# A change to a kernel

A Trainium2 kernel in raw Bass. Each change is traced through the code before it is run; then its result is given, and at the end why.

## The inputs

From the reference program:

~~~python
kernel_name = 'mk_cond_resid_d4_seqx_r8_7f0c8b'
~~~

The reference program's inputs, by name, type and shape:

~~~text
x: float32 [32, 32, 256]
itok_B_0_7: int32 [32]
itok_Bx257_0_4111: int32 [32, 257]
itok_B_37_3939: int32 [32]
itok_B_1_198: int32 [32]
itok_B_0_6: int32 [32]
L0_cond_weights: float32 [8, 32, 32]
L1_cond_Wq: float32 [256, 256]
L1_cond_Wk: float32 [128, 256]
L1_cond_Wv: float32 [128, 256]
L1_cond_Wo: float32 [256, 256]
L1_cond_q_norm_scale: float32 [32]
L1_cond_k_norm_scale: float32 [32]
L1_cond_k_blocks: float32 [4112, 4, 16, 32]
L1_cond_v_blocks: float32 [4112, 4, 16, 32]
L2_cond_weights: float32 [200, 32, 32]
L3_cond_W: float32 [256, 256]
L3_cond_A: float32 [8, 16, 256]
L3_cond_Bm: float32 [8, 256, 16]
L3_cond_scalings: float32 [8]
~~~

## The kernel

This version passes the check below. Parts that the changes do not touch are left out, as marked.

~~~python
import concourse.bass as bass
from concourse import mybir
from contextlib import ExitStack
F32 = mybir.dt.float32
I32 = mybir.dt.int32
U32 = mybir.dt.uint32
ALU = mybir.AluOpType
ACT = mybir.ActivationFunctionType
AX_X = mybir.AxisListType.X
P = 128
B, T, D = 32, 32, 256
G, HPG, HD = 4, 2, 32
H = G * HPG
BLOCK, NBLK, NPHYS = 16, 257, 4112
WINDOW = 128
SCALE = 256.0 ** -0.5
EPS = 1e-6
NT = B * T // P
BPT = P // T
NS = WINDOW // BLOCK + 3
NW = 3
SP_ = NS * BLOCK
CH = (96, 80)
NU = NW * B
GB = 8
NG = B // GB
PG = 12 * GB
NR = NS * GB
NO = (NS - NW) * GB
KVW = 2 * G * HD
BIG = 1e30
PI = 3.1415925
TWO_PI = (6.28125, 0.0019350051879882812, 3.019916050561733e-07)
MAGIC = 12582912.0
_C = [("ident", 128), ("ones", 128), ("u1", NU), ("j0", NU), ("invf", 16), ("s8", NG + 1), ("b257", NG + 1), ("own", NG), ("t", 1),
      ("j1", NT), ("aid", 1), ("halfpi", 1)]
C_AT, NC_ = {}, 0
for _n, _w in _C:
    C_AT[_n] = (NC_, _w)
    NC_ += _w
_I = [("kvtok", NT), ("kvrow", NG + 1), ("kvb", B), ("subj", NT), ("cond", NT), ("adapt", B), ("row", NT)]
I_AT, NI_ = {}, 0
for _n, _w in _I:
    I_AT[_n] = (NI_, _w)
    NI_ += _w
NPOS = NT + NG + 1 + B
NMASK = WINDOW // BLOCK + 1
NA = BLOCK - 1 + T
HT = NT // 2
MR = 12
PR = 3
def program(nc, x, ints, consts, fdata, table, masks, kv, w0, w2, wqkv, wo, w3, ball, out):
    kv_new = nc.dram_tensor("kv_new", (NU, BLOCK * KVW), F32, kind="Internal").ap()
    v_win = nc.dram_tensor("v_win", (NG, NS, BLOCK, GB, P), F32, kind="Internal").ap()
    x_rows = x.rearrange("(i p) f -> p i f", p=P)
    out_rows = out.rearrange("(i p) f -> p i f", p=P)
    ctx = ExitStack()
    with ctx:
        def sb(name, shape, dt=F32):
            return ctx.enter_context(nc.sbuf_tensor(name, shape, dt))
        def pb(name, shape, dt=F32):
            return ctx.enter_context(nc.psum_tensor(name, shape, dt))
        def sem(name):
            return ctx.enter_context(nc.semaphore(name))
        cst = sb("cst", [P, NC_])
        ii = sb("ii", [P, NI_], I32)
        fd = sb("fd", [P, 65])
        xs = sb("xs", [P, NT, D])
        wqkv_sb = sb("wqkv_sb", [P, 2, 512])
        wo_sb = sb("wo_sb", [P, HPG, D])
        w3_sb = sb("w3_sb", [P, 2, 384])
        ball_sb = sb("ball_sb", [P, D])
        win = sb("win", [PG, NG, BLOCK * KVW])
        KT = sb("KT", [P, 2, GB, NS, BLOCK])
        qT = sb("qT", [P, B, HPG, T])
        mask = sb("mask", [P, MR, SP_])
        w0bd = sb("w0bd", [P, NT, P])
        w2bd = sb("w2bd", [P, NT, P])
        x0T = sb("x0T", [P, NT, 2, P])
        q = sb("q", [P, NT, H * HD])
        kvn = sb("kvn", [P, NT, KVW])
# ... lines 82 to 89 left out
        CC = sb("CC", [P, NT, 4, 16])
        SS = sb("SS", [P, NT, 4, 16])
# ... lines 92 to 100 left out
        tbk = sb("tbk", [PG, NG], I32)
# ... lines 102 to 104 left out
        iov = sb("iov", [PG, NG], I32)
# ... lines 106 to 111 left out
        mx = sb("mx", [P, B, 2])
        nmx = sb("nmx", [P, B, 2])
        ssum = sb("ssum", [P, B, 2])
        rs = sb("rs", [P, B, 2])
        V = sb("V", [CH[0], 2, 2, GB, P])
        own = V[:, :, :, :, :].rearrange("p a c b f -> p (a c b f)")
        scratch = KT[:, :, :, :, :].rearrange("p a b s o -> p (a b s o)")
        m_a, m_b, m_c = (scratch[:, k * NT * NU:(k + 1) * NT * NU].rearrange("p (i u) -> p i u", u=NU)
                         for k in range(3))
        sm = sb("sm", [P, 2, 2, SP_])
        pr = sb("pr", [P, PR, 2, SP_])
        PT = sb("PT", [CH[0], 2, 2, 2, P])
        oT = sb("oT", [P, 2, HPG, P])
        x1 = sb("x1", [P, 2, D])
        x2T = sb("x2T", [P, 2, 2, P])
        xaT = sb("xaT", [P, 2, P])
        res = sb("res", [P, 2, D])
        def C(name):
            a, w = C_AT[name]
            return cst[:, a:a + w]
        def I(name):
            a, w = I_AT[name]
            return ii[:, a:a + w]
        ident = C("ident")
        ps = [pb(f"ps{i}", [P, 512]) for i in range(8)]
        PS_S, PS_P, PS_W, PS_Q, PS_O, PS_X, PS_Y = (0, 1), 2, 3, 4, 5, 6, 7
        names = ("ints consts fdata wqkv wo w3 ball tab pre it rep repp im tbz i0 i2 own tbk row cand pch trig sin rope idx "
                 "w0bd w2bd w3i x0p x0s kvp kve qp qe xtp xte sqs ss rt rot qtp qte wp we wev vst "
                 "scp smx nm ex rc pn ptp pte ob oe x1p x1e x2p x2e xap xae yp ye dch").split()
        S = {n: sem("s_" + n) for n in names}
        win_sem = [sem(f"s_win_{i}") for i in range(NG)]
        w0_sem = [sem(f"s_w0_{i}") for i in range(NT)]
        w2_sem = [sem(f"s_w2_{i}") for i in range(NT)]
        ov_sem = [sem(f"s_ov_{i}") for i in range(NG)]
# ... lines 146 to 152 left out
        LAG_P, LAG_O = 2, 3
        def tail_tile(n, stage):
            m = n - LAG_O - stage
            return m // BPT if m >= 0 and m % BPT == BPT - 1 and m < B else None
        STEPS = B + LAG_O + 6
        WF = BLOCK // 4
        def window_fill_at(n):
            first = 1 if n < GB else GB - WF
            f = (n // GB + 1) * WF + n % GB - first
            return f if first <= n % GB < first + WF and n < B and f < NG * WF else None
        def window_bank(f):
            return (PS_W, PS_Q, PS_X, PS_Y)[f] if f < WF else PS_W
        X_FIRST = 4
        X_AT = {0: (4,), 2: (5, 6, 7)}
        Q_AT = {3: 4, 4: 5, 5: 6, 6: 7}
        def u_row(a, n=NT, m=NU):
            return a.unsqueeze(1).broadcast_to([P, n, m])
        def u_col(a, n=NT, m=NU):
            return a.unsqueeze(2).broadcast_to([P, n, m])
        off_b = fa[:, 1, NT + NG + 1:NPOS]
        @block.sync
        def _(sp):
# ... lines 175 to 177 left out
                tiles = slice(HT * half, HT * half + HT)
                sp.dma_start(xs[:, tiles, :], x_rows[:, tiles, :]).then_inc(x_sem[half], 16)
            sp.wait_ge(S["own"], 16)
            sp.dma_start(kv_new, own).then_inc(S["pre"], 16)
            for g in range(NG):
                sp.wait_ge(ov_sem[g], 16)
                rows = win[:, g, :].rearrange("p (o c) -> p o c", c=KVW)[:, :, P:KVW]
                for s in range(NS):
                    sp.dma_start(v_win[g, s].rearrange("o b f -> b o f"), rows[GB * s:GB * s + GB])\
                        .then_inc(S["vst"], 16)
                sp.wait_ge(S["vst"], 16 * NS * (g + 1))
                if g >= 2:
                    sp.wait_ge(S["ob"], GB * (g - 1))
                v_rows = v_win[g].rearrange("s o b f -> (s o) (b f)")
                for c in range(2):
                    sp.dma_start(V[0:CH[c], g % 2, c, :, :].rearrange("p b f -> p (b f)"),
                                 v_rows[c * CH[0]:c * CH[0] + CH[c], :]).then_inc(v_sem[g], 16)
        @block.gpsimd
        def _(pool):
            def gather(dst, src, idx, s, **kw):
                pool.indirect_dma_start(out=dst, out_offset=None, in_=src,
                                        in_offset=bass.IndirectOffsetOnAxis(ap=idx, axis=0), **kw).then_inc(s, 16)
            def load_mask(b):
                if b >= MR:
                    pool.wait_ge(S["smx"], 2 * (b - MR + 1))
                gather(mask[:, b % MR, :], masks, im[:, b:b + 1], mask_sem[b % MR])
            def load_mix(wbd, w, idx, i, sems):
                gather(wbd[:, i, :], w, idx[:, i:i + 1], sems[i])
            def load_table(g):
                gather(tb[:, g:g + 1], table, it[0:PG, g:g + 1], tabown if g == NG else S["tab"],
                       bounds_check=B * NBLK - 1, oob_is_err=False)
            def load_window(g):
                gather(win[:, g, :], kv, tbk[:, g:g + 1], win_sem[g], bounds_check=NPHYS - 1, oob_is_err=False)
            placed = [0]
            def order(ins):
                placed[0] += 1
                ins.then_inc(S["pch"], 1)
                pool.wait_ge(S["pch"], placed[0])
            nc.gpsimd.memset(tb[:, :], 2 * NPHYS).then_inc(S["tbz"], 1)
            pool.wait_ge(S["i0"], 1)
            for i in range(2):
                load_mix(w0bd, w0, i0, i, w0_sem)
            pool.wait_ge(S["it"], 1)
            pool.wait_ge(S["tbz"], 1)
            load_table(NG)
            for i in range(2, 4):
                load_mix(w0bd, w0, i0, i, w0_sem)
            for g in range(NG):
                load_table(g)
            pool.wait_ge(tabown, 16)
            gather(own, kv, tb[:, NG:NG + 1], S["own"], bounds_check=NPHYS - 1, oob_is_err=False)
            for i in range(4, NT):
                load_mix(w0bd, w0, i0, i, w0_sem)
            pool.wait_ge(S["row"], 3)
            order(nc.gpsimd.tensor_tensor(tj[:, :].rearrange("p (k b) -> p k b", k=NW),
                                 C("j0").rearrange("p (k b) -> p k b", k=NW),
# ... lines 234 to 237 left out
            nc.gpsimd.tensor_tensor(m_b[:, :, 2 * B:NU], m_b[:, :, 2 * B:NU], m_c[:, :, 2 * B:NU], ALU.mult)\
                .then_inc(S["cand"], 1)
            pool.wait_ge(S["im"], 1)
            for b in range(2):
                load_mask(b)
            pool.wait_ge(S["tbk"], 1)
            load_window(0)
            for b in range(2, 4):
                load_mask(b)
            load_window(1)
            for b in range(4, 6):
                load_mask(b)
            pool.wait_ge(S["idx"], 1)
            pool.wait_ge(S["pre"], 16)
            for i in range(NT):
                pool.wait_ge(S["kve"], i + 1)
                pool.wait_ge(S["rot"], i // HT + 1)
                pool.indirect_dma_start(
                    out=kv_new.rearrange("u (o c) -> (u o) c", o=BLOCK),
                    out_offset=bass.IndirectOffsetOnAxis(ap=isc[:, i:i + 1], axis=0),
                    in_=kvn[:, i, :], in_offset=None,
                    bounds_check=NU * BLOCK - 1, oob_is_err=False).then_inc(sc_sem, 16)
            pool.wait_ge(sc_sem, 16 * NT)
            def overlay(g):
                pool.wait_ge(win_sem[g], 16)
                gather(win[:, g, :], kv_new, iov[:, g:g + 1], ov_sem[g], bounds_check=NU - 1, oob_is_err=False)
            overlay(0)
            overlay(1)
            for b in range(6, MR):
                load_mask(b)
            for i in range(4):
                load_mix(w2bd, w2, i2, i, w2_sem)
            pool.wait_ge(v_sem[0], 32)
            load_window(2)
            load_window(3)
            load_mix(w2bd, w2, i2, 4, w2_sem)
            load_mix(w2bd, w2, i2, 5, w2_sem)
            overlay(2)
            for b in range(MR, MR + 4):
                load_mask(b)
            overlay(3)
            load_mix(w2bd, w2, i2, 6, w2_sem)
            load_mix(w2bd, w2, i2, 7, w2_sem)
            for b in range(MR + 4, B):
                load_mask(b)
        def acopy(dst, src):
            return nc.scalar.activation(dst, src, ACT.Copy)
        def window_out(f, copy):
            g, o = f // WF, 4 * (f % WF)
            engine = nc.scalar if copy is acopy else nc.vector
            engine.wait_ge(S["wp"], f + 1)
            copy(KT[:, g % 2, :, :, o:o + 4].rearrange("p b s o -> p o s b"),
                 ps[window_bank(f)][:, 0:4 * NR].rearrange("p (o s b) -> p o s b", o=4, b=GB))\
                .then_inc(S["we" if copy is acopy else "wev"], 1)
        def part(n):
            return (G if n < 2 else H), n % 2
        @block.scalar
        def _(act):
            act.dma_start(wqkv_sb[:, :, :], wqkv).then_inc(S["wqkv"], 16)
            act.dma_start(fd[:, :], fdata).then_inc(S["fdata"], 16)
            act.wait_ge(S["trig"], 1)
            nc.scalar.activation(sinT[:, :, :], sinT[:, :, :], ACT.Sin).then_inc(S["sin"], 1)
            nc.scalar.activation(cosT[:, :, :], cosT[:, :, :], ACT.Sin, bias=C("halfpi"), scale=-1.0)\
                .then_inc(S["sin"], 1)
            act.dma_start(wo_sb[:, :, :], wo).then_inc(S["wo"], 16)
            act.dma_start(w3_sb[:, :, :], w3).then_inc(S["w3"], 16)
            act.dma_start(ball_sb[:, :], ball).then_inc(S["ball"], 16)
            def x0T_out(i):
                act.wait_ge(S["x0p"], i + 1)
                acopy(x0T[:, i, :, :].rearrange("p a b -> p (a b)"), ps[i % 2][:, 0:256]).then_inc(S["x0s"], 1)
            def squares(n):
                nh, half = part(n)
                tiles = slice(HT * half, HT * half + HT)
                if n >= 1:
                    act.wait_ge(S["ss"], n)
                src = kvn if n < 2 else q
                act.wait_ge(S["kve" if n < 2 else "qe"], HT * (half + 1))
                nc.scalar.activation(sq[:, :, 0:nh * HD], src[:, tiles, 0:nh * HD], ACT.Square).then_inc(S["sqs"], 1)
            def root(n):
                nh, _half = part(n)
                act.wait_ge(S["ss"], n + 1)
                nc.scalar.activation(st[:, 1, 0:nh * HT], st[:, 0, 0:nh * HT], ACT.Sqrt).then_inc(S["rt"], 1)
            def q_raw(i):
                act.wait_ge(S["qp"], i + 1)
                acopy(q[:, i, :], ps[4 + i % 2][:, 0:256]).then_inc(S["qe"], 1)
            def x0_out(i):
                act.wait_ge(S["xtp"], i + 1)
                acopy(xs[:, i, :], ps[6 + i % 2][:, 0:256]).then_inc(S["xte"], 1)
            x0T_out(0)
            for i in range(NT):
                if i == HT:
                    x0T_out(i)
                if i + 1 not in (HT, NT):
                    x0T_out(i + 1)
                act.wait_ge(S["kvp"], i + 1)
                acopy(kvn[:, i, :], ps[2 + i % 2][:, 0:KVW]).then_inc(S["kve"], 1)
                if i == HT - 1:
                    squares(0)
# ... lines 336 to 339 left out
            root(1)
            squares(2)
            for i in range(HT, NT):
                q_raw(i)
            root(2)
            squares(3)
            for i in range(X_FIRST):
                x0_out(i)
            for f in (0, 1):
                window_out(f, acopy)
            root(3)
            for n in range(STEPS):
                if (i := tail_tile(n, 5)) is not None:
                    act.wait_ge(S["yp"], i + 1)
                    if i >= 2:
                        act.wait_ge(out_sem[i % 2], 16 * (i // 2))
                    acopy(res[:, i % 2, :], ps[PS_Y][:, 0:256]).then_inc(S["ye"], 1)
                    act.wait_ge(S["ye"], i + 1)
                    act.dma_start(out_rows[:, i, :], res[:, i % 2, :]).then_inc(out_sem[i % 2], 16)
                m = n - LAG_P
                if 0 <= m < B:
                    act.wait_ge(S["ptp"], m + 1)
                    if m >= 2:
                        act.wait_ge(S["ob"], m - 1)
                    for c in range(2):
                        last = acopy(PT[0:CH[c], m % 2, c, :, :].rearrange("p b c -> p (b c)"),
                                     ps[PS_P][0:CH[c], 256 * c:256 * c + 256])
                    last.then_inc(S["pte"], 1)
                for i in X_AT.get(n, ()):
                    x0_out(i)
                if (f := window_fill_at(n)) is not None:
                    window_out(f, acopy)
                if n < B:
                    act.wait_ge(S["nm"], n + 1)
                    if n >= PR:
                        act.wait_ge(S["ptp"], n - PR + 1)
                    for p in range(2):
                        nc.scalar.activation(pr[:, n % PR, p, :], sm[:, n % 2, p, :], ACT.Exp,
                                             bias=nmx[:, n, p:p + 1], scale=SCALE,
                                             accum_out=ssum[:, n, p:p + 1]).then_inc(S["ex"], 1)
            for j in range(2):
                act.wait_ge(out_sem[j], 16 * NT // 2)
        @block.vector
        def _(dve):
            chain = [0]
            def link(ins):
                chain[0] += 1
                ins.then_inc(S["dch"], 1)
                dve.wait_ge(S["dch"], chain[0])
            v = nc.vector
            dve.wait_ge(S["ints"], 16)
            v.scalar_tensor_tensor(out=i0[:, :], in0=I("subj"), scalar=float(P), in1=I("row"), op0=ALU.mult,
                                   op1=ALU.add).then_inc(S["i0"], 1)
# ... lines 393 to 399 left out
            off_tok = fa[:, 1, 0:NT]
            dve.wait_ge(S["consts"], 16)
            link(v.tensor_tensor(fr[:, 0, :], slot_row, C("s8"), ALU.add))
            link(v.tensor_scalar(fr[:, 0, :], fr[:, 0, :], 0.0, float(NBLK - 1), ALU.max, ALU.min))
# ... lines 404 to 423 left out
            def mixing(wbd, sems, i, name):
                dve.wait_ge(sems[i], 16)
                v.tensor_tensor(wbd[:, i, :], wbd[:, i, :], ident, ALU.add).then_inc(S[name], 1)
            for i in range(HT):
                mixing(w0bd, w0_sem, i, "w0bd")
# ... lines 429 to 446 left out
            def rope(n, stages=range(6)):
                nh, half = part(n)
                w = nh * HD
                tiles = slice(HT * half, HT * half + HT)
                s = [st[:, k, 0:nh * HT] for k in range(8)]
                a = 2 if n < 2 else 0
                def heads(t):
                    return t.rearrange("p i (h d) -> p i h d", d=HD)
                def table(t):
                    return t[:, tiles, a:a + 2, :].rearrange("p i a d -> p i (a d)").unsqueeze(2)\
                        .broadcast_to([P, HT, nh, HD])
                raw = heads((kvn if n < 2 else q)[:, tiles, 0:w])
                y, tc, tsn = heads(yn[:, :, 0:w]), heads(tc_[:, :, 0:w]), heads(ts_[:, :, 0:w])
                for stage in stages:
                    if stage == 0:
                        dve.wait_ge(S["sqs"], n + 1)
                        link(v.tensor_reduce(s[2].rearrange("p (i h) -> p i h", h=nh), heads(sq[:, :, 0:w]), AX_X,
                                             ALU.add))
                        v.tensor_scalar(s[0], s[2], 1.0 / HD, EPS, ALU.mult, ALU.add).then_inc(S["ss"], 1)
                    elif stage == 1:
                        v.tensor_tensor(tc, raw, table(CC), ALU.mult)
                    elif stage == 2:
                        link(v.tensor_tensor(tsn, raw, table(SS), ALU.mult))
                    elif stage == 3:
                        v.tensor_tensor(y[:, :, :, 0:16], tc[:, :, :, 0:16], tsn[:, :, :, 16:32], ALU.subtract)
                        v.tensor_tensor(y[:, :, :, 16:32], tc[:, :, :, 16:32], tsn[:, :, :, 0:16], ALU.add)
                    elif stage == 4:
                        dve.wait_ge(S["rt"], n + 1)
                        link(v.reciprocal(s[3], s[1]))
                        link(v.tensor_tensor(s[4], s[3], s[3], ALU.mult))
                        link(v.tensor_tensor(s[5], s[4], s[0], ALU.mult))
                        link(v.tensor_scalar(s[6], s[5], -0.5, 1.5, ALU.mult, ALU.add))
                        link(v.tensor_tensor(s[7], s[3], s[6], ALU.mult))
                    else:
                        v.tensor_tensor(raw, y, s[7].rearrange("p (i h) -> p i h", h=nh).unsqueeze(3)
                                        .broadcast_to([P, HT, nh, HD]), ALU.mult).then_inc(S["rot"], 1)
            def spread(k, src):
                v.tensor_scalar(rep[:, k, :], ident[0:NU, 0:NU], src, None, ALU.mult).then_inc(S["rep"], 1)
            def spread_out(k):
                dve.wait_ge(S["repp"], k + 1)
                link(v.tensor_copy(wr[:, k, :], ps[7][:, P * k:P * k + NU]))
            dve.wait_ge(tabown, 16)
            dve.wait_ge(S["tab"], 16 * NG)
            link(v.tensor_copy(tbf[:, :], tb[:, :]))
            v.tensor_tensor(tbk[:, :], tbf[:, 0:NG], C("own")[0:PG], ALU.add).then_inc(S["tbk"], 1)
            spread(0, tbf[:, NG:NG + 1])
            spread_out(0)
# ... lines 494 to 504 left out
                mixing(w0bd, w0_sem, i, "w0bd")
# ... lines 506 to 518 left out
            blk_tok, rep_tok = tw[:, 0, 0, :], tw[:, 0, 1, :]
            dve.wait_ge(S["cand"], 2)
            link(v.tensor_tensor(m_a[:, :, :], u_row(wr[:, 0, :]), u_col(blk_tok), ALU.is_equal))
            link(v.tensor_tensor(m_b[:, :, :], m_b[:, :, :], m_a[:, :, :], ALU.mult))
            link(v.tensor_reduce(tk[:, 5, :], m_b[:, :, :], AX_X, ALU.max))
            link(v.tensor_tensor(tk[:, 6, :], tk[:, 5, :], C("j1"), ALU.is_gt))
            link(v.scalar_tensor_tensor(out=tk[:, 7, :], in0=rep_tok, scalar=float(BLOCK), in1=tk[:, 4, :],
                                        op0=ALU.mult, op1=ALU.add))
            link(v.scalar_tensor_tensor(out=tk[:, 7, :], in0=tk[:, 6, :], scalar=65536.0, in1=tk[:, 7, :],
                                        op0=ALU.mult, op1=ALU.add))
            v.tensor_scalar(isc[:, :], tk[:, 7, :], -float(BLOCK), None, ALU.add).then_inc(S["idx"], 1)
            def q_out(i, bank):
                dve.wait_ge(S["qtp"], i + 1)
                v.tensor_copy(qT[:, BPT * i:BPT * i + BPT, :, :].rearrange("p b h t -> p h b t"),
                              ps[bank][:, 0:256].rearrange("p (h b t) -> p h b t", h=HPG, b=BPT))\
                    .then_inc(S["qte"], 1)
            for n in range(1, 3):
                rope(n)
            for i in range(HT):
                q_out(i, i % 2)
            rope(3, range(3))
            for f in (2, 3):
                window_out(f, v.tensor_copy)
            dve.wait_ge(S["w3"], 16)
            for c in range(2):
                v.tensor_tensor(w3_sb[:, c, c * P:(c + 1) * P], w3_sb[:, c, c * P:(c + 1) * P], ident, ALU.add)\
                    .then_inc(S["w3i"], 1)
            for n in range(STEPS):
                if (i := tail_tile(n, 1)) is not None:
                    dve.wait_ge(S["ob"], BPT * (i + 1))
                    v.tensor_copy(oT[:, i % 2, :, :].rearrange("p h (b t) -> p b h t", b=BPT),
                                  ps[PS_O][:, 0:256].rearrange("p (b h t) -> p b h t", b=BPT, h=HPG))\
                        .then_inc(S["oe"], 1)
                if (i := tail_tile(n, 2)) is not None:
                    dve.wait_ge(S["x1p"], i + 1)
                    v.tensor_tensor(x1[:, i % 2, :], ps[PS_X][:, 0:256], xs[:, i, :], ALU.add).then_inc(S["x1e"], 1)
                if (i := tail_tile(n, 3)) is not None:
                    dve.wait_ge(S["x2p"], i + 1)
                    v.tensor_copy(x2T[:, i % 2, :, :].rearrange("p a b -> p (a b)"), ps[PS_X][:, 256:512])\
                        .then_inc(S["x2e"], 1)
                if (i := tail_tile(n, 4)) is not None:
                    dve.wait_ge(S["xap"], i + 1)
                    v.tensor_tensor(xaT[:, i % 2, :].rearrange("p (b t) -> p b t", b=BPT),
                                    ps[PS_X][:, 0:P].rearrange("p (b t) -> p b t", b=BPT),
                                    m3[:, BPT * i:BPT * i + BPT].unsqueeze(2).broadcast_to([P, BPT, T]),
                                    ALU.mult).then_inc(S["xae"], 1)
                if n < B:
                    dve.wait_ge(S["scp"], n + 1)
                    dve.wait_ge(mask_sem[n % MR], 16 * (n // MR + 1))
                    if n >= 2:
                        dve.wait_ge(S["ex"], 2 * (n - 1))
                    for p in range(2):
                        v.tensor_tensor_reduce(
                            out=sm[:, n % 2, p, :], in0=ps[PS_S[p]][:, 0:SP_], in1=mask[:, n % MR, :],
                            scale=1.0, scalar=-3e38, op0=ALU.add, op1=ALU.max, accum_out=mx[:, n, p:p + 1])\
                            .then_inc(S["smx"], 1)
                    dve.wait_ge(S["smx"], 2 * (n + 1))
                    v.tensor_scalar(nmx[:, n, :], mx[:, n, :], -SCALE, None, ALU.mult).then_inc(S["nm"], 1)
                m = n - 1
                if 0 <= m < B:
                    dve.wait_ge(S["ex"], 2 * (m + 1))
                    v.reciprocal(rs[:, m, :], ssum[:, m, :]).then_inc(S["rc"], 1)
                    dve.wait_ge(S["rc"], m + 1)
                    v.tensor_tensor(pr[:, m % PR, :, :], pr[:, m % PR, :, :],
                                    rs[:, m, :].unsqueeze(2).broadcast_to([P, 2, SP_]), ALU.mult)\
                        .then_inc(S["pn"], 1)
                if n in (0, 1, 2):
                    rope(3, [n + 3])
                if n in Q_AT:
                    q_out(Q_AT[n], PS_Q)
                if n >= 6 and n % BPT == 2 and n // BPT <= NT:
                    mixing(w2bd, w2_sem, n // BPT - 1, "w2bd")
        @block.tensor
        def _(pe):
            mm = nc.tensor.matmul
            pe.wait_ge(S["consts"], 16)
            def replicate(k):
                pe.wait_ge(S["rep"], k + 1)
                mm(ps[7][:, P * k:P * k + NU], C("ones")[0:NU, :], rep[:, k, :], start=True, stop=True)\
                    .then_inc(S["repp"], 1)
            def x0(i):
                if i % HT == 0:
                    pe.wait_ge(x_sem[i // HT], 16)
                pe.wait_ge(S["w0bd"], i + 1)
                if i >= 2:
                    pe.wait_ge(S["x0s"], i - 1)
                for c in range(2):
                    last = mm(ps[i % 2][:, c * P:(c + 1) * P], xs[:, i, c * P:(c + 1) * P], w0bd[:, i, :],
                              start=True, stop=True)
                last.then_inc(S["x0p"], 1)
            def project(i, bank, cols, done):
                for c in range(2):
                    last = mm(ps[bank][:, 0:256], x0T[:, i, c, :], wqkv_sb[:, c, cols:cols + 256], start=(c == 0),
                              stop=(c == 1))
                last.then_inc(S[done], 1)
            x0(0)
            pe.wait_ge(S["wqkv"], 16)
            for i in range(NT):
                if i == HT:
                    x0(i)
                if i + 1 not in (HT, NT):
                    x0(i + 1)
                pe.wait_ge(S["x0s"], i + 1)
                if i >= 2:
                    pe.wait_ge(S["kve"], i - 1)
                project(i, 2 + i % 2, 256, "kvp")
                if i == 1:
# ... lines 626 to 628 left out
            for i in range(NT):
                if i >= 2:
                    pe.wait_ge(S["qe"], i - 1)
                project(i, 4 + i % 2, 0, "qp")
            def q_transpose(i, bank):
                pe.wait_ge(S["rot"], 3 + i // HT)
                for h in range(HPG):
                    last = nc.tensor.transpose(ps[bank][:, h * P:(h + 1) * P], q[:, i, h * P:(h + 1) * P], ident)
                last.then_inc(S["qtp"], 1)
            for i in range(HT):
                if i >= 2:
                    pe.wait_ge(S["qte"], i - 1)
                q_transpose(i, i % 2)
            def residual(i):
                if i == 1:
                    pe.wait_ge(S["idx"], 1)
                if i >= 2:
                    pe.wait_ge(S["xte"], i - 1)
                mm(ps[6 + i % 2][:, 0:256], w0bd[:, i, :], xs[:, i, :], start=True, stop=True).then_inc(S["xtp"], 1)
            for i in range(X_FIRST):
                residual(i)
            def window_fill(f):
                g, o = f // WF, 4 * (f % WF)
                if f % WF == 0:
                    pe.wait_ge(ov_sem[g], 16)
                if f in (2, 3):
                    pe.wait_ge(S["xte"], X_FIRST)
                if f >= WF:
                    pe.wait_ge(S["we"], max(1, f - 2))
                for k in range(4):
                    last = nc.tensor.transpose(ps[window_bank(f)][:, k * NR:(k + 1) * NR],
                                               win[0:NR, g, (o + k) * KVW:(o + k) * KVW + P], ident[0:NR, 0:NR])
                last.then_inc(S["wp"], 1)
            pe.wait_ge(S["qe"], NT)
            for f in range(WF):
                window_fill(f)
            pe.wait_ge(S["qte"], HT)
            def scores(b):
                if b % GB == 0:
                    pe.wait_ge(S["we"], WF * (b // GB + 1) - 2)
                    if b == 0:
                        pe.wait_ge(S["wev"], 2)
                if b == BPT * HT:
                    pe.wait_ge(S["qte"], NT)
                if b >= 1:
                    pe.wait_ge(S["smx"], 2 * b)
                for g in range(G):
                    rows = slice(32 * g, 32 * g + 32)
                    last = mm(ps[PS_S[g // 2]][64 * (g % 2):64 * (g % 2) + 64, 0:SP_],
                              qT[rows, b, :, :].rearrange("p h t -> p (h t)"),
                              KT[rows, b // GB % 2, b % GB, :, :].rearrange("p s o -> p (s o)"), start=True, stop=True)
                last.then_inc(S["scp"], 1)
            def p_transpose(b):
                pe.wait_ge(S["pn"], b + 1)
                if b >= 1:
                    pe.wait_ge(S["pte"], b)
                for c in range(2):
                    for p in range(2):
                        last = nc.tensor.transpose(ps[PS_P][0:CH[c], (2 * c + p) * P:(2 * c + p + 1) * P],
                                                   pr[:, b % PR, p, c * CH[0]:c * CH[0] + CH[c]], ident)
                last.then_inc(S["ptp"], 1)
            def pv(b):
                pe.wait_ge(S["pte"], b + 1)
                if b % GB == 0:
                    pe.wait_ge(v_sem[b // GB], 32)
                j = b % BPT
                if j == 0 and b >= BPT:
                    pe.wait_ge(S["oe"], b // BPT)
                for g in range(G):
                    for c in range(2):
                        last = mm(ps[PS_O][32 * g:32 * g + 32, 64 * j:64 * j + 64],
                                  V[0:CH[c], b // GB % 2, c, b % GB, 32 * g:32 * g + 32],
                                  PT[0:CH[c], b % 2, c, g // 2, 64 * (g % 2):64 * (g % 2) + 64],
                                  start=(c == 0), stop=(c == 1))
                last.then_inc(S["ob"], 1)
            def tail_x1(i):
                if i == 0:
                    pe.wait_ge(S["wo"], 16)
                pe.wait_ge(S["oe"], i + 1)
                if i >= 1:
                    pe.wait_ge(S["xae"], i)
                for h in range(HPG):
                    last = mm(ps[PS_X][:, 0:256], oT[:, i % 2, h, :], wo_sb[:, h, :], start=(h == 0),
                              stop=(h == HPG - 1))
                last.then_inc(S["x1p"], 1)
            def tail_x2(i):
                pe.wait_ge(S["x1e"], i + 1)
                pe.wait_ge(S["w2bd"], i + 1)
                for c in range(2):
                    last = mm(ps[PS_X][:, 256 + c * P:256 + (c + 1) * P], x1[:, i % 2, c * P:(c + 1) * P],
                              w2bd[:, i, :], start=True, stop=True)
                last.then_inc(S["x2p"], 1)
            def tail_xa(i):
                if i == 0:
                    pe.wait_ge(S["w3i"], 2)
                pe.wait_ge(S["x2e"], i + 1)
                for c in range(2):
                    last = mm(ps[PS_X][:, 0:P], w3_sb[:, c, 256:384], x2T[:, i % 2, c, :], start=(c == 0),
                              stop=(c == 1))
                last.then_inc(S["xap"], 1)
                if i >= 1:
                    pe.wait_ge(S["ye"], i)
                for c in range(2):
                    mm(ps[PS_Y][:, 0:256], x2T[:, i % 2, c, :], w3_sb[:, c, 0:256], start=(c == 0), stop=False)
            def tail_y(i):
                if i == 0:
                    pe.wait_ge(S["ball"], 16)
                pe.wait_ge(S["xae"], i + 1)
                mm(ps[PS_Y][:, 0:256], xaT[:, i % 2, :], ball_sb[:, :], start=False, stop=True)\
                    .then_inc(S["yp"], 1)
            for n in range(STEPS):
# ... lines 740 to 742 left out
                    p_transpose(n - LAG_P)
                for i in X_AT.get(n, ()):
                    residual(i)
                if (f := window_fill_at(n)) is not None:
                    window_fill(f)
                if n in Q_AT:
                    if n - 1 in Q_AT:
                        pe.wait_ge(S["qte"], Q_AT[n])
                    q_transpose(Q_AT[n], PS_Q)
                for stage, tail in ((1, tail_x1), (2, tail_x2), (3, tail_xa), (4, tail_y)):
                    if (i := tail_tile(n, stage)) is not None:
                        tail(i)
                if 0 <= n - LAG_O < B:
                    pv(n - LAG_O)
def _constants(np):
    p = np.arange(P)
    c = np.zeros((P, NC_), np.float32)
    def put(name, a):
        o, w = C_AT[name]
        c[:, o:o + w] = a
# ... lines 763 to 774 left out
    put("b257", NBLK * batch + 65536 * (slot >= NS))
    put("own", 2 * NPHYS * ((p >= NO) & (p < NR))[:, None])
    put("t", (p % T)[:, None])
    put("j1", P * np.arange(NT)[None, :] + p[:, None] + 1)
    put("aid", (p // 16)[:, None])
    put("halfpi", np.pi / 2)
    return c
def _masks(np):
    s, a, rel = np.ogrid[0:NMASK, 0:NA, 0:SP_]
    seen = (rel > a) & (rel <= a + WINDOW) & (rel >= WINDOW - BLOCK * s)
    return np.where(seen, 0.0, -BIG).astype(np.float32).reshape(NMASK * NA, SP_)
def kernel(**inputs):
    import numpy as np
# ... lines 788 to 790 left out
    def tok(v):
        return np.repeat(v.reshape(NT, BPT).T, T, axis=0)
    def row(v):
        return np.broadcast_to(v[None, :], (P, B))
    kvl = a["itok_B_37_3939"].astype(np.int32)
    ints = np.concatenate([tok(kvl), np.tile(kvl.reshape(NG, GB).T, (P // GB, 1)),
                           np.tile(kvl, BPT)[:, None], row(kvl),
# ... lines 798 to 806 left out
    def blocks(w):
        wide = np.zeros((w.shape[0], BPT, HD, BPT, HD), np.float32)
        for j in range(BPT):
            wide[:, j, :, j, :] = w
        return wide.reshape(-1, P)
    def split(w):
        return w.reshape(2, P, -1).transpose(1, 0, 2)
# ... lines 814 to 827 left out
    aps = {k: nc.dram_tensor(k, v.shape, mybir.dt.from_np(v.dtype), kind="ExternalInput").ap()
           for k, v in arrays.items()}
    out = nc.dram_tensor("out", (B * T, D), F32, kind="ExternalOutput").ap()
# ... lines 831 to 835 left out
~~~

## The check

Each version is built for the chip and then run in the instruction-level simulator with its race detector on. The run must end, and the outputs must be finite and agree with the reference within bounds. A version can fail by a data race, a semaphore race, a deadlock, NaN or inf, wrong values, a read of memory that it has not written, or a refusal by the build. The simulator fills memory that was never written with NaN and refuses most reads of bytes that still belong to an earlier tile.

## Change 1, to the kernel above

~~~diff
--- before.py
+++ after.py
@@ -2,6 +2,7 @@
 from concourse import mybir
 from contextlib import ExitStack
 F32 = mybir.dt.float32
+F32R = mybir.dt.float32r
 I32 = mybir.dt.int32
 U32 = mybir.dt.uint32
 ALU = mybir.AluOpType
@@ -33,7 +34,7 @@
 TWO_PI = (6.28125, 0.0019350051879882812, 3.019916050561733e-07)
 MAGIC = 12582912.0
 _C = [("ident", 128), ("ones", 128), ("u1", NU), ("j0", NU), ("invf", 16), ("s8", NG + 1), ("b257", NG + 1), ("own", NG), ("t", 1),
-      ("j1", NT), ("aid", 1), ("halfpi", 1)]
+      ("j1", NT), ("aid", 1), ("halfpi", 1), ("pair", 2)]
 C_AT, NC_ = {}, 0
 for _n, _w in _C:
     C_AT[_n] = (NC_, _w)
@@ -48,6 +49,7 @@
 NA = BLOCK - 1 + T
 HT = NT // 2
 MR = 12
+WR = 3
 PR = 3
 def program(nc, x, ints, consts, fdata, table, masks, kv, w0, w2, wqkv, wo, w3, ball, out):
     kv_new = nc.dram_tensor("kv_new", (NU, BLOCK * KVW), F32, kind="Internal").ap()
@@ -70,9 +72,9 @@
         wo_sb = sb("wo_sb", [P, HPG, D])
         w3_sb = sb("w3_sb", [P, 2, 384])
         ball_sb = sb("ball_sb", [P, D])
-        win = sb("win", [PG, NG, BLOCK * KVW])
-        KT = sb("KT", [P, 2, GB, NS, BLOCK])
-        qT = sb("qT", [P, B, HPG, T])
+        win = sb("win", [PG, WR, BLOCK * KVW])
+        KT = [sb(f"KT_{part}", [P, 2, GB, NS, BLOCK], F32R) for part in ("high", "low")]
+        qT = [sb(f"qT_{part}", [P, B // 2, 2, HPG * T], F32R) for part in ("high", "low")]
         mask = sb("mask", [P, MR, SP_])
         w0bd = sb("w0bd", [P, NT, P])
         w2bd = sb("w2bd", [P, NT, P])
@@ -115,17 +117,18 @@
         rs = sb("rs", [P, B, 2])
         V = sb("V", [CH[0], 2, 2, GB, P])
         own = V[:, :, :, :, :].rearrange("p a c b f -> p (a c b f)")
-        scratch = KT[:, :, :, :, :].rearrange("p a b s o -> p (a b s o)")
+        scratch = sb("scratch", [P, 3 * NT * NU])
         m_a, m_b, m_c = (scratch[:, k * NT * NU:(k + 1) * NT * NU].rearrange("p (i u) -> p i u", u=NU)
                          for k in range(3))
-        sm = sb("sm", [P, 2, 2, SP_])
-        pr = sb("pr", [P, PR, 2, SP_])
-        PT = sb("PT", [CH[0], 2, 2, 2, P])
-        oT = sb("oT", [P, 2, HPG, P])
+        sm = scratch[:, 0:4 * SP_].rearrange("p (r a n) -> p r a n", r=2, a=2)
+        pr = scratch[:, 4 * SP_:(4 + 2 * PR) * SP_].rearrange("p (r a n) -> p r a n", r=PR, a=2)
+        over = x0T[:, :, :, :].rearrange("p i a b -> p (i a b)")
+        PT = over[0:CH[0], 0:8 * P].rearrange("p (r c a x) -> p r c a x", r=2, c=2, a=2)
+        oT = over[:, 8 * P:12 * P].rearrange("p (r h x) -> p r h x", r=2, h=HPG)
         x1 = sb("x1", [P, 2, D])
         x2T = sb("x2T", [P, 2, 2, P])
         xaT = sb("xaT", [P, 2, P])
-        res = sb("res", [P, 2, D])
+        res = over[:, 12 * P:16 * P].rearrange("p (r f) -> p r f", r=2)
         def C(name):
             a, w = C_AT[name]
             return cst[:, a:a + w]
@@ -136,7 +139,7 @@
         ps = [pb(f"ps{i}", [P, 512]) for i in range(8)]
         PS_S, PS_P, PS_W, PS_Q, PS_O, PS_X, PS_Y = (0, 1), 2, 3, 4, 5, 6, 7
         names = ("ints consts fdata wqkv wo w3 ball tab pre it rep repp im tbz i0 i2 own tbk row cand pch trig sin rope idx "
-                 "w0bd w2bd w3i x0p x0s kvp kve qp qe xtp xte sqs ss rt rot qtp qte wp we wev vst "
+                 "w0bd w2bd w3i x0p x0s kvp kve qp qe xtp xte sqs ss rt rot qtp qhe qte wp we wl vst "
                  "scp smx nm ex rc pn ptp pte ob oe x1p x1e x2p x2e xap xae yp ye dch").split()
         S = {n: sem("s_" + n) for n in names}
         win_sem = [sem(f"s_win_{i}") for i in range(NG)]
@@ -164,7 +167,7 @@
             return (PS_W, PS_Q, PS_X, PS_Y)[f] if f < WF else PS_W
         X_FIRST = 4
         X_AT = {0: (4,), 2: (5, 6, 7)}
-        Q_AT = {3: 4, 4: 5, 5: 6, 6: 7}
+        Q_AT = {6: 4, 9: 5, 13: 6, 17: 7}
         def u_row(a, n=NT, m=NU):
             return a.unsqueeze(1).broadcast_to([P, n, m])
         def u_col(a, n=NT, m=NU):
@@ -181,7 +184,7 @@
             sp.dma_start(kv_new, own).then_inc(S["pre"], 16)
             for g in range(NG):
                 sp.wait_ge(ov_sem[g], 16)
-                rows = win[:, g, :].rearrange("p (o c) -> p o c", c=KVW)[:, :, P:KVW]
+                rows = win[:, g % WR, :].rearrange("p (o c) -> p o c", c=KVW)[:, :, P:KVW]
                 for s in range(NS):
                     sp.dma_start(v_win[g, s].rearrange("o b f -> b o f"), rows[GB * s:GB * s + GB])\
                         .then_inc(S["vst"], 16)
@@ -207,7 +210,7 @@
                 gather(tb[:, g:g + 1], table, it[0:PG, g:g + 1], tabown if g == NG else S["tab"],
                        bounds_check=B * NBLK - 1, oob_is_err=False)
             def load_window(g):
-                gather(win[:, g, :], kv, tbk[:, g:g + 1], win_sem[g], bounds_check=NPHYS - 1, oob_is_err=False)
+                gather(win[:, g % WR, :], kv, tbk[:, g:g + 1], win_sem[g], bounds_check=NPHYS - 1, oob_is_err=False)
             placed = [0]
             def order(ins):
                 placed[0] += 1
@@ -260,7 +263,7 @@
             pool.wait_ge(sc_sem, 16 * NT)
             def overlay(g):
                 pool.wait_ge(win_sem[g], 16)
-                gather(win[:, g, :], kv_new, iov[:, g:g + 1], ov_sem[g], bounds_check=NU - 1, oob_is_err=False)
+                gather(win[:, g % WR, :], kv_new, iov[:, g:g + 1], ov_sem[g], bounds_check=NU - 1, oob_is_err=False)
             overlay(0)
             overlay(1)
             for b in range(6, MR):
@@ -269,6 +272,7 @@
                 load_mix(w2bd, w2, i2, i, w2_sem)
             pool.wait_ge(v_sem[0], 32)
             load_window(2)
+            pool.wait_ge(S["wl"], WF)
             load_window(3)
             load_mix(w2bd, w2, i2, 4, w2_sem)
             load_mix(w2bd, w2, i2, 5, w2_sem)
@@ -282,13 +286,13 @@
                 load_mask(b)
         def acopy(dst, src):
             return nc.scalar.activation(dst, src, ACT.Copy)
-        def window_out(f, copy):
+        def keys(part, f):
             g, o = f // WF, 4 * (f % WF)
-            engine = nc.scalar if copy is acopy else nc.vector
-            engine.wait_ge(S["wp"], f + 1)
-            copy(KT[:, g % 2, :, :, o:o + 4].rearrange("p b s o -> p o s b"),
-                 ps[window_bank(f)][:, 0:4 * NR].rearrange("p (o s b) -> p o s b", o=4, b=GB))\
-                .then_inc(S["we" if copy is acopy else "wev"], 1)
+            return (KT[part][:, g % 2, :, :, o:o + 4].rearrange("p b s o -> p o s b"),
+                    ps[window_bank(f)][:, 0:4 * NR].rearrange("p (o s b) -> p o s b", o=4, b=GB))
+        def queries(part, i, j, bank):
+            b = BPT * (i % HT)
+            return qT[part][:, b:b + BPT, j, :], ps[bank][:, 0:256].rearrange("p (b x) -> p b x", b=BPT)
         def part(n):
             return (G if n < 2 else H), n % 2
         @block.scalar
@@ -343,10 +347,22 @@
                 q_raw(i)
             root(2)
             squares(3)
+            def keys_high(f):
+                act.wait_ge(S["wp"], f + 1)
+                acopy(*keys(0, f)).then_inc(S["we"], 1)
+            def q_high(i, bank):
+                act.wait_ge(S["qtp"], i + 1)
+                if i >= HT:
+                    act.wait_ge(S["scp"], BPT * (i - HT + 1))
+                for j in range(2):
+                    dst, src = queries(0, i, j, bank)
+                    nc.scalar.activation(dst, src, ACT.Copy, scale=C("pair")[:, j:j + 1]).then_inc(S["qhe"], 1)
+            for i in range(HT):
+                q_high(i, i % 2)
             for i in range(X_FIRST):
                 x0_out(i)
-            for f in (0, 1):
-                window_out(f, acopy)
+            for f in range(WF):
+                keys_high(f)
             root(3)
             for n in range(STEPS):
                 if (i := tail_tile(n, 5)) is not None:
@@ -368,7 +384,9 @@
                 for i in X_AT.get(n, ()):
                     x0_out(i)
                 if (f := window_fill_at(n)) is not None:
-                    window_out(f, acopy)
+                    keys_high(f)
+                if n in Q_AT:
+                    q_high(Q_AT[n], PS_Q)
                 if n < B:
                     act.wait_ge(S["nm"], n + 1)
                     if n >= PR:
@@ -527,18 +545,24 @@
             link(v.scalar_tensor_tensor(out=tk[:, 7, :], in0=tk[:, 6, :], scalar=65536.0, in1=tk[:, 7, :],
                                         op0=ALU.mult, op1=ALU.add))
             v.tensor_scalar(isc[:, :], tk[:, 7, :], -float(BLOCK), None, ALU.add).then_inc(S["idx"], 1)
-            def q_out(i, bank):
-                dve.wait_ge(S["qtp"], i + 1)
-                v.tensor_copy(qT[:, BPT * i:BPT * i + BPT, :, :].rearrange("p b h t -> p h b t"),
-                              ps[bank][:, 0:256].rearrange("p (h b t) -> p h b t", h=HPG, b=BPT))\
-                    .then_inc(S["qte"], 1)
+            def q_low(i, bank):
+                dve.wait_ge(S["qhe"], 2 * (i + 1))
+                for j in range(2):
+                    dst, src = queries(1, i, j, bank)
+                    ins = v.scalar_tensor_tensor(out=dst, in0=src, scalar=C("pair")[:, j:j + 1],
+                                                 in1=queries(0, i, j, bank)[0], op0=ALU.mult, op1=ALU.subtract)
+                ins.then_inc(S["qte"], 1)
+            def keys_low(f):
+                dve.wait_ge(S["we"], f + 1)
+                dst, src = keys(1, f)
+                v.tensor_tensor(dst, src, keys(0, f)[0], ALU.subtract).then_inc(S["wl"], 1)
             for n in range(1, 3):
                 rope(n)
             for i in range(HT):
-                q_out(i, i % 2)
-            rope(3, range(3))
-            for f in (2, 3):
-                window_out(f, v.tensor_copy)
+                q_low(i, i % 2)
+            rope(3, range(1))
+            for f in range(WF):
+                keys_low(f)
             dve.wait_ge(S["w3"], 16)
             for c in range(2):
                 v.tensor_tensor(w3_sb[:, c, c * P:(c + 1) * P], w3_sb[:, c, c * P:(c + 1) * P], ident, ALU.add)\
@@ -582,10 +606,12 @@
                     v.tensor_tensor(pr[:, m % PR, :, :], pr[:, m % PR, :, :],
                                     rs[:, m, :].unsqueeze(2).broadcast_to([P, 2, SP_]), ALU.mult)\
                         .then_inc(S["pn"], 1)
-                if n in (0, 1, 2):
-                    rope(3, [n + 3])
+                if n < 5:
+                    rope(3, [n + 1])
+                if (f := window_fill_at(n)) is not None:
+                    keys_low(f)
                 if n in Q_AT:
-                    q_out(Q_AT[n], PS_Q)
+                    q_low(Q_AT[n], PS_Q)
                 if n >= 6 and n % BPT == 2 and n // BPT <= NT:
                     mixing(w2bd, w2_sem, n // BPT - 1, "w2bd")
         @block.tensor
@@ -633,7 +659,9 @@
             def q_transpose(i, bank):
                 pe.wait_ge(S["rot"], 3 + i // HT)
                 for h in range(HPG):
-                    last = nc.tensor.transpose(ps[bank][:, h * P:(h + 1) * P], q[:, i, h * P:(h + 1) * P], ident)
+                    last = nc.tensor.transpose(
+                        ps[bank][:, 0:256].rearrange("p (b h t) -> p b h t", b=BPT, h=HPG)[:, :, h, :],
+                        q[:, i, h * P:(h + 1) * P], ident)
                 last.then_inc(S["qtp"], 1)
             for i in range(HT):
                 if i >= 2:
@@ -654,10 +682,10 @@
                 if f in (2, 3):
                     pe.wait_ge(S["xte"], X_FIRST)
                 if f >= WF:
-                    pe.wait_ge(S["we"], max(1, f - 2))
+                    pe.wait_ge(S["wl"], 1 if f == WF else f)
                 for k in range(4):
                     last = nc.tensor.transpose(ps[window_bank(f)][:, k * NR:(k + 1) * NR],
-                                               win[0:NR, g, (o + k) * KVW:(o + k) * KVW + P], ident[0:NR, 0:NR])
+                                               win[0:NR, g % WR, (o + k) * KVW:(o + k) * KVW + P], ident[0:NR, 0:NR])
                 last.then_inc(S["wp"], 1)
             pe.wait_ge(S["qe"], NT)
             for f in range(WF):
@@ -665,18 +693,17 @@
             pe.wait_ge(S["qte"], HT)
             def scores(b):
                 if b % GB == 0:
-                    pe.wait_ge(S["we"], WF * (b // GB + 1) - 2)
-                    if b == 0:
-                        pe.wait_ge(S["wev"], 2)
+                    pe.wait_ge(S["wl"], WF * (b // GB + 1))
                 if b == BPT * HT:
                     pe.wait_ge(S["qte"], NT)
                 if b >= 1:
                     pe.wait_ge(S["smx"], 2 * b)
-                for g in range(G):
-                    rows = slice(32 * g, 32 * g + 32)
-                    last = mm(ps[PS_S[g // 2]][64 * (g % 2):64 * (g % 2) + 64, 0:SP_],
-                              qT[rows, b, :, :].rearrange("p h t -> p (h t)"),
-                              KT[rows, b // GB % 2, b % GB, :, :].rearrange("p s o -> p (s o)"), start=True, stop=True)
+                for p in range(2):
+                    rows = slice(64 * p, 64 * p + 64)
+                    for q_part, k_part in ((0, 0), (0, 1), (1, 0)):
+                        last = mm(ps[PS_S[p]][:, 0:SP_], qT[q_part][rows, b % (B // 2), :, :].rearrange("p j x -> p (j x)"),
+                                  KT[k_part][rows, b // GB % 2, b % GB, :, :].rearrange("p s o -> p (s o)"),
+                                  start=(q_part + k_part == 0), stop=(q_part == 1))
                 last.then_inc(S["scp"], 1)
             def p_transpose(b):
                 pe.wait_ge(S["pn"], b + 1)
@@ -746,7 +773,7 @@
                 if (f := window_fill_at(n)) is not None:
                     window_fill(f)
                 if n in Q_AT:
-                    if n - 1 in Q_AT:
+                    if Q_AT[n] > HT:
                         pe.wait_ge(S["qte"], Q_AT[n])
                     q_transpose(Q_AT[n], PS_Q)
                 for stage, tail in ((1, tail_x1), (2, tail_x2), (3, tail_xa), (4, tail_y)):
@@ -778,6 +805,7 @@
     put("j1", P * np.arange(NT)[None, :] + p[:, None] + 1)
     put("aid", (p // 16)[:, None])
     put("halfpi", np.pi / 2)
+    put("pair", p[:, None] // HD % 2 == np.arange(2)[None, :])
     return c
 def _masks(np):
     s, a, rel = np.ogrid[0:NMASK, 0:NA, 0:SP_]
~~~

### Trace

1. Hunks in order.
   - Header: `F32R`, constant `pair` (2 columns), `WR = 3`.
   - Buffers: `win` goes from 4 slots to 3. `KT` and `qT` become high/low lists in F32R, and `qT` holds `B // 2` = 16 batches. `scratch` gets its own tensor, with `sm` and `pr` as views of it. `PT`, `oT`, `res` become views of `x0T`.
   - Semaphores: `qhe` and `wl` come in, `wev` goes.
   - `Q_AT` goes from steps 3..6 to `{6: 4, 9: 5, 13: 6, 17: 7}`.
   - SP and Pool index `win` with `g % WR`; Pool adds `wait_ge(S["wl"], WF)`.
   - ACT writes the high parts (`keys_high`, `q_high`) and DVE the low parts (`keys_low`, `q_low`). `rope(3)` is spread over steps 0..4.
   - PE: strided transpose output, the wait of `window_fill` moves to `wl`, scores are three accumulating matmuls per pair, and the guard before `q_transpose` changes.
   - `put("pair", ...)`.

2. Space, per partition. `KT` +11264, `qT` +8192, `scratch` +9216, `pair` +8. `win` -16384, `sm` -2816, `pr` -4224, `PT` -4096, `oT` -2048, `res` -2048. The net is -2936 bytes, so the sum shrinks.

3. Can slot 0 of `win` be overwritten too early? Window 3 is the only reuse. `pool.wait_ge(v_sem[0], 32)` comes after SP's wait for all `vst` of g=0, so the DRAM stores have read the slot. `wl` >= 4 means `keys_low(3)` has ended, hence `wp` >= 4, and fills 0..3 have read it. `overlay(3)` waits `win_sem[3]`. The `wl` wait is satisfiable: fills 0..3 need only `ov_sem[0]` (overlay(0) is issued earlier), `qe` and `xte` >= 4. These two waits close the ring.

4. Views of `scratch`: 2304 words. `sm` takes 0..704, `pr` 704..1760. DVE waits `cand` >= 2 and links through its chain before `idx`, so Pool's and DVE's uses of `m_a`, `m_b`, `m_c` end before DVE writes `sm`. ACT writes `pr` after `nm`, which DVE posts later still. Closed.

5. Views of `x0T`: 2048 words. `PT` is 0..1024, `oT` 1024..1536, `res` 1536..2048. The last readers are the `qp` projections, and ACT waited `qp` up to 8 in `q_raw`. DVE writes `oT` after `ob`, which PE posts after those projections. No overlap in time.

6. New operands. `q_low` reads one PSUM tensor plus SBUF `qT` high, and both start at partition 0. `C("pair")[:, j:j+1]` is a [P,1] scalar, written by the consts load. Do the wider matmuls compute the same scores? With K = 64 and M = 128, column block j keeps only group 2p+j, because `pair` zeroes the other 32 rows. Output rows 64j.. match the old placement. Start falls on (0,0) and stop on (1,0); the dropped low-by-low product is tiny. The two pairs use different row tiles and different banks (0 and 1). The builder's treatment of F32R and of a 3-D transpose output cannot be read from the print.

7. Transpose layout: `(b h t)` with h fixed gives each head its 4x32 columns, and `queries` reads `(b x)` with x = (h t). This agrees with `qT[part][:, b:b+4, j, :]`.

8. Bank order for keys. Fill 4 (step 1) needs bank 3 free and waits `wl` >= 1. Fill 5 waits `wl` >= 5, fill 6 `wl` >= 6. `keys_low(f)` waits `we` >= f+1, so ACT and DVE do not read the bank together. Fills 8..11 fall in steps 12..15 and write KT slot 0 after scores(7) was issued on the in-order PE, with ACT behind `wp`. scores(8) waits `wl` >= 8, met by `keys_low(7)` at step 4. Removed `wev` is covered by `wl` >= 4 at b = 0.

9. `rope(3)`: stage 0 in the prelude, stages 1..5 at steps 0..4. Stage 4 waits `rt` >= 4, and ACT's `root(3)` stands before its loop. `rot` reaches 4 at step 4, before `q_transpose(4)` at step 6 waits for 3+1. Sound.

10. The `qT` ring. Tiles 4..7 reuse slots 0..3, 4..7, 8..11 and 12..15. `q_high(i)` waits `scp` >= `BPT * (i - HT + 1)`: 4, 8, 12, 16. At its steps 6, 9, 13, 17 these are already issued. Overwriting is guarded, and that explains the late `Q_AT` steps: tile 7 cannot be written before scores(15).

11. Does the reader's wait fit the new steps? In `scores`, unchanged: `if b == BPT * HT: pe.wait_ge(S["qte"], NT)`. BPT = 4 and HT = 4, so at b = 16 PE waits `qte` >= 8. Count `qte`: one per `q_low`. Prelude i = 0..3 gives 4; step 6 gives 5; step 9 gives 6; step 13 gives 7; step 17 gives 8. The eighth comes from `q_low(7)`, which waits `qhe` >= 16. That comes from `q_high(7)`, which waits `qtp` >= 8. `qtp` 8 is posted by `q_transpose(7, PS_Q)`, issued by PE itself at step 17.

12. Where does PE issue scores(16)? The three lines at the head of its loop (740 to 742) are left out. The printed rest starts with `p_transpose(n - LAG_P)`. At step 18 that is p_transpose(16), which needs `pn` >= 17 and so scores(16). DVE at step n waits `scp` >= n+1. The call therefore sits at the head of a step, naturally step 16. Even one step later it would stand before the `Q_AT` branch of step 17. Printed code after `p_transpose` has no call to scores. So PE stops on `qte` >= 8 with the value at 7, and the transpose that would raise it lies behind that wait in PE's own stream.

13. Could anything else raise `qte`? Only `q_low` increments it, and DVE's calls are those in step 11. In the old table the last transpose was at step 6, ten steps before b = 16, so the wait was harmless there. Now DVE waits `scp` >= 17 in step 16, ACT waits `nm` >= 17, and PE waits on `qte`. Nothing moves.

14. Are earlier steps clean? Bank 4 at step 6 was last read for fill 1, and `wl` >= 4 was waited in scores(0). `q_transpose(5)` waits `qte` >= 5, met at step 6; `q_transpose(6)` waits 6, met at step 9. Pool and SP never feed `qte`. No earlier race shows.

15. Weighing. The self-wait of PE at b = 16 is certain on every schedule and depends on no timing. A build refusal over F32R or the strided transpose output is possible but unsupported by any printed line. Forecast: the run hangs at scores(16), with outputs for the later batches never produced.

Verdict before the run: it deadlocks (chance of passing: 2 in 100).

### Result

The version deadlocked.

~~~text
DeadlockException: Deadlock detected!
simulate(): machine quiescent with 5 timeline(s) still parked — deadlock:
  Core 0: PE waits for DVE, DVE waits for PE.
  Core 0: PE is stuck at I-2083 (EventSemaphore, just before kernel.py:704): s_qte (Sem142) is 7 and must be >= 8. DVE I-1312 (TensorScalarPtr, kernel.py:552) would add 1, but comes 18 instructions after I-1288, where DVE is stuck.
  Core 0: DVE is stuck at I-1288 (EventSemaphore, just before kernel.py:595): s_scp (Sem147) is 16 and must be >= 17. PE I-2089 (Matmult, kernel.py:704) would add 1, but comes 6 instructions after I-2083, where PE is stuck; 15 more instructions would add to it.
  Core 0: SP is stuck at I-118 (DMACopy, kernel.py:196): s_ob (Sem155) is 13 and must be >= 16. PE I-2108 (Matmult, kernel.py:726) would add 1, but comes 22 instructions after I-2083, where PE is stuck; 18 more instructions would add to it.
  Core 0: PL is stuck at I-377 (RegisterMove, just before kernel.py:201): s_smx (Sem148) is 32 and must be >= 34. DVE I-2650 (ISA, kernel.py:595) would add 1, but comes 2 instructions after I-1288, where DVE is stuck; 31 more instructions would add to it.
  Core 0: ACT is stuck at I-656 (EventSemaphore, just before kernel.py:288): s_ptp (Sem153) is 14 and must be >= 15. PE I-2095 (Matmult, kernel.py:714) would add 1, but comes 11 instructions after I-2083, where PE is stuck; 17 more instructions would add to it.
~~~

## Trying a fix

Steps 11 to 13 found it: PE at I-2083 holds `s_qte` at 7, needing 8, before scores(16). A repair must let each batch wait only for its tile: `b // BPT + 1`, so 5 to 8. This keeps the change's `Q_AT` steps.

~~~diff
--- before.py
+++ after.py
@@ -695,6 +695,6 @@
                 if b % GB == 0:
                     pe.wait_ge(S["wl"], WF * (b // GB + 1))
-                if b == BPT * HT:
-                    pe.wait_ge(S["qte"], NT)
+                if b >= BPT * HT and b % BPT == 0:
+                    pe.wait_ge(S["qte"], b // BPT + 1)
                 if b >= 1:
                     pe.wait_ge(S["smx"], 2 * b)
~~~

Batches 16, 20, 24 and 28 wait for counts 5, 6, 7 and 8, whose `q_low` calls stand at steps 6, 9, 13 and 17. Each lies ahead of its reader, and `qhe` orders ACT's high parts too. Overwrites stay guarded by `scp`. The remaining risk is a fault after step 16 that the hang hid, such as a wrong score or a race in window 3; the printed waits show none. Chance of passing: 90 in 100.

The patched version passed the check.

The pass confirms that the per-tile wait removes the deadlock and that no second fault shows within the check; it was not run on a chip. The patch cures the fault: each batch still waits for its own queries, and `Q_AT` and the `qT` ring stay. It gives up nothing of the change. The "must" of the try is too strict, since the wait is not the only place where a repair can start. Another place is `Q_AT`, moving tile 7 from step 17 to 15 under the old wait, which was not tried.

## Why change 1 failed

The deciding rule comes from the code and the message: a wait cannot be met by work queued behind it on the same engine, nor by another engine that is itself waiting for such work. The code shows the first path, through `q_transpose(7)`. The message names the second: DVE's `q_low(7)` stands behind its wait for scores(16), which stands behind PE's wait. In the kernel before the change the last transpose came well ahead of the wait for the full count, which protected it. A chip would hang too; the Trainium skill's page "Debugging Trainium Hangs" lists unsatisfiable semaphore waits as a cause.

The trace in hindsight. Steps 11 and 12 decided it. Step 13 is false on one wait: "ACT waits `nm` >= 17". In step 16, m = 14, and ACT first meets `act.wait_ge(S["ptp"], m + 1)`, so it is stuck at `ptp` >= 15, as the message says; the cause is unaffected. Step 12 rested on the left-out head of PE's loop. The message confirms its placement: `ptp` stands at 14, so PE stopped before `p_transpose(14)` in step 16. Step 6's open doubt about F32R and the strided transpose output, repeated in step 15, is settled as to the build: it was accepted and ran to this point. The patched version's pass settles the values within the simulator.

To carry over. When a schedule table moves a producer to a later step, recount every wait on its semaphore at the step where it stands, above all a wait for the final total on the engine that also issues the producer.
